# A change to a kernel

A Trainium2 kernel in Tile for eight cores. Each change is traced through the code before it is run; then its result is given, and at the end why.

## The inputs

From the reference program:

~~~python
kernel_name = 'mk_decoder_postln_d1_seqx_r4_3c1b0a'
~~~

The reference program's inputs, by name, type and shape, before any split over the cores:

~~~text
x: bfloat16 [16, 256, 256]
ctx_1024: bfloat16 [16, 256, 256]
L0_attn_Wq: bfloat16 [256, 256]
L0_attn_bq: bfloat16 [256]
L0_attn_Wk: bfloat16 [256, 256]
L0_attn_bk: bfloat16 [256]
L0_attn_Wv: bfloat16 [256, 256]
L0_attn_bv: bfloat16 [256]
L0_attn_Wo: bfloat16 [256, 256]
L0_attn_bo: bfloat16 [256]
L0_xattn_in_proj_w: bfloat16 [768, 256]
L0_xattn_in_proj_b: bfloat16 [768]
L0_xattn_out_proj_w: bfloat16 [256, 256]
L0_xattn_out_proj_b: bfloat16 [256]
L0_ffn_router_weight: bfloat16 [32, 256]
L0_ffn_router_bias: bfloat16 [32]
L0_ffn_gate_w: bfloat16 [32, 128, 256]
L0_ffn_up_w: bfloat16 [32, 128, 256]
L0_ffn_down_w: bfloat16 [32, 256, 128]
L0_ffn_shared_gate_w: bfloat16 [256, 256]
L0_ffn_shared_up_w: bfloat16 [256, 256]
L0_ffn_shared_down_w: bfloat16 [256, 256]
~~~

## The kernel

This version passes the check below.

~~~python
import concourse.bass as bass
import concourse.tile as tile
from concourse import mybir
BF = mybir.dt.bfloat16
HF = mybir.dt.float16
F32 = mybir.dt.float32
U32 = mybir.dt.uint32
A = mybir.AluOpType
AF = mybir.ActivationFunctionType
AX = mybir.AxisListType
EPS = 1e-5
ALWAYS = 12
STEPS = [12, 16, 20]
SIZES = [4, 4, 12]
LAG = 3
def input_shard_spec():
    s = (("core_a", "core_b", "hbm"), None, None)
    return {"x": s, "ctx_1024": s}
def kernel(tc, ins, outs):
    nc = tc.nc
    out = outs[0]
    mm = nc.tensor.matmul
    W = {k: ins["L0_" + k] for k in (
        "attn_Wq", "attn_bq", "attn_Wk", "attn_bk", "attn_Wv", "attn_bv", "attn_Wo", "attn_bo",
        "xattn_in_proj_w", "xattn_in_proj_b", "xattn_out_proj_w", "xattn_out_proj_b",
        "ffn_router_weight", "ffn_router_bias", "ffn_gate_w", "ffn_up_w", "ffn_down_w",
        "ffn_shared_gate_w", "ffn_shared_up_w", "ffn_shared_down_w")}
    with tc.sbuf_pool(name="const", bufs=1) as cp, \
         tc.sbuf_pool(name="work", bufs=2) as wp, \
         tc.psum_pool(name="ps", bufs=6) as pp, \
         tc.psum_pool(name="acc", bufs=1) as ap_:
        def T(shape, dt=BF, name=None):
            return cp.tile(shape, dt, name=name, tag=name)
        def PS(shape, dt=F32):
            return pp.tile(shape, dt, name="ps", tag="ps")
        xf = ins["x"][:, :, :].rearrange("b s d -> (b s) d")
        cf = ins["ctx_1024"][:, :, :].rearrange("b s d -> (b s) d")
        xT = T([128, 2, 512], name="xT")
        nc.sync.dma_start_transpose(xT[:], xf)
        wq = T([128, 2, 256], name="wq")
        wk = T([128, 2, 256], name="wk")
        wv = T([128, 2, 256], name="wv")
        bqc = T([128, 2], name="bqc")
        bkc = T([128, 2], name="bkc")
        bvc = T([128, 2], name="bvc")
        for t, k in ((wq, "attn_Wq"), (wk, "attn_Wk"), (wv, "attn_Wv")):
            nc.scalar.dma_start(out=t[:], in_=W[k][:, :].rearrange("(k p) d -> p k d", p=128))
        with nc.allow_non_contiguous_dma(reason="bias columns"):
            for t, k in ((bqc, "attn_bq"), (bkc, "attn_bk"), (bvc, "attn_bv")):
                nc.gpsimd.dma_start(out=t[:], in_=W[k][:].rearrange("(k p) -> p k", p=128))
        xn = T([128, 4, 256], name="xn")
        nc.gpsimd.dma_start(out=xn[:], in_=xf.rearrange("(t p) d -> p t d", p=128))
        bo_bc = T([128, 256], name="bo_bc")
        nc.gpsimd.dma_start(out=bo_bc[:], in_=W["attn_bo"][:].partition_broadcast(128))
        box_bc = T([128, 256], name="box_bc")
        nc.gpsimd.dma_start(out=box_bc[:], in_=W["xattn_out_proj_b"][:].partition_broadcast(128))
        rb_bc = T([128, 32], name="rb_bc")
        nc.gpsimd.dma_start(out=rb_bc[:], in_=W["ffn_router_bias"][:].partition_broadcast(128))
        bx = T([128, 6], name="bx")
        with nc.allow_non_contiguous_dma(reason="bias columns"):
            nc.gpsimd.dma_start(out=bx[:], in_=W["xattn_in_proj_b"][:].rearrange("(k p) -> p k", p=128))
        ctxT = T([128, 2, 512], name="ctxT")
        nc.sync.dma_start_transpose(ctxT[:], cf)
        wxT = T([128, 2, 768], name="wxT")
        nc.sync.dma_start_transpose(wxT[:], W["xattn_in_proj_w"][:, :])
        woT = T([128, 2, 256], name="woT")
        nc.sync.dma_start_transpose(woT[:], W["attn_Wo"][:, :])
        woxT = T([128, 2, 256], name="woxT")
        nc.sync.dma_start_transpose(woxT[:], W["xattn_out_proj_w"][:, :])
        ctxD = T([128, 2, 8, 2, 64], name="ctxD")
        for k in range(2):
            for h in range(2):
                nc.sync.dma_start(out=ctxD[:, k, :, h, :], in_=ctxT[:, k, :].rearrange("p (c q) -> p c q", c=8))
        rwT = T([128, 2, 32], name="rwT")
        nc.sync.dma_start_transpose(rwT[:], W["ffn_router_weight"][:, :])
        gT = T([128, 2, 34 * 128], name="gT")
        uT = T([128, 2, 34 * 128], name="uT")
        dT = T([128, 34, 256], name="dT")
        gw = W["ffn_gate_w"][:, :, :].rearrange("e i h -> (e i) h")
        uw = W["ffn_up_w"][:, :, :].rearrange("e i h -> (e i) h")
        dw = W["ffn_down_w"][:, :, :].rearrange("e h i -> (e h) i")
        nc.sync.dma_start_transpose(gT[:, :, 32 * 128:], W["ffn_shared_gate_w"][:, :])
        nc.sync.dma_start_transpose(uT[:, :, 32 * 128:], W["ffn_shared_up_w"][:, :])
        nc.sync.dma_start_transpose(dT[:, 32:34, :], W["ffn_shared_down_w"][:, :])
        for c in range(8):
            s = slice(c * 512, (c + 1) * 512)
            nc.sync.dma_start_transpose(gT[:, :, s], gw[s, :])
            nc.sync.dma_start_transpose(uT[:, :, s], uw[s, :])
            nc.sync.dma_start_transpose(dT[:, c * 4:(c + 1) * 4, :].rearrange("p e h -> p (e h)").unsqueeze(1), dw[c * 1024:(c + 1) * 1024, :])
        warm = T([128, 256], name="warm")
        nc.vector.memset(warm[:], 0.0)
        ident = T([128, 128], name="ident")
        nc.gpsimd.memset(ident[:], 1.0)
        nc.gpsimd.affine_select(out=ident[:], in_=ident[:], pattern=[[-1, 128]], compare_op=A.is_equal, fill=0.0, base=0, channel_multiplier=1)
        identh = T([128, 128], HF, name="identh")
        nc.gpsimd.tensor_copy(identh[:], ident[:])
        maskc = T([128, 8], F32, name="maskc")
        nc.vector.memset(maskc[:], 1.0)
        nc.gpsimd.affine_select(out=maskc[:], in_=maskc[:], pattern=[[-16, 8]], compare_op=A.is_ge, fill=0.0, base=0, channel_multiplier=1)
        nc.gpsimd.affine_select(out=maskc[:], in_=maskc[:], pattern=[[16, 8]], compare_op=A.is_ge, fill=0.0, base=15, channel_multiplier=-1)
        selh = T([128, 16, 64], name="selh")
        nc.gpsimd.memset(selh[:], 1.0)
        nc.gpsimd.affine_select(out=selh[:], in_=selh[:], pattern=[[-1, 16], [0, 64]], compare_op=A.is_equal, fill=0.0, base=0, channel_multiplier=1)
        half = T([128, 4], F32, name="half")
        nc.gpsimd.memset(half[:], -0.5)
        iota32 = T([128, 128], F32, name="iota32")
        nc.gpsimd.iota(iota32[:], pattern=[[1, 128]], base=0, channel_multiplier=0, allow_small_or_imprecise_dtypes=True)
        vbd = T([128, 8, 8, 34], name="vbd")
        nc.vector.memset(vbd[:], 0.0)
        nc.vector.memset(vbd[0:64, :, :, 16:17], 1.0)
        nc.vector.memset(vbd[64:128, :, :, 33:34], 1.0)
        revi = T([128, 32], F32, name="revi")
        nc.gpsimd.iota(revi[:], pattern=[[-1, 32]], base=31, channel_multiplier=0, allow_small_or_imprecise_dtypes=True)
        revc = T([128, 1], F32, name="revc")
        nc.gpsimd.iota(revc[:], pattern=[[0, 1]], base=31, channel_multiplier=-1, allow_small_or_imprecise_dtypes=True)
        ecol = T([128, 1], name="ecol")
        nc.vector.memset(ecol[:], 0.0)
        nc.gpsimd.iota(ecol[0:32, :], pattern=[[0, 1]], base=0, channel_multiplier=128, allow_small_or_imprecise_dtypes=True)
        onec = T([128, 128], name="onec")
        nc.vector.memset(onec[:], 1.0)
        negm = T([128, 4, 128], HF, name="negm")
        nc.vector.memset(negm[:], 0.0)
        wt = [T([128, 2, 128], name=f"wt{b}") for b in range(2)]
        mskb = [T([128, 2, 128], name=f"mskb{b}") for b in range(2)]
        tmpx = [T([128, 2, 36], F32, name=f"tmpx{b}") for b in range(2)]
        t8s = [T([128, 2, 8], F32, name=f"t8s{b}") for b in range(2)]
        gsx = [T([128, 2, 8], F32, name=f"gsx{b}") for b in range(2)]
        for b in range(2):
            nc.vector.memset(wt[b][:], 0.0)
            nc.vector.memset(mskb[b][:], 0.0)
            nc.vector.memset(tmpx[b][:], -1e30)
            nc.vector.memset(t8s[b][:], -1e30)
            nc.vector.memset(gsx[b][:], -1e30)
        onef = T([128, 64], F32, name="onef")
        nc.vector.memset(onef[:], 1.0)
        bxf = T([128, 6], F32, name="bxf")
        qb = T([128, 2], F32, name="qb")
        m_sb = T([128, 2, 256], HF, name="m_sb")
        c_sb = T([128, 2], F32, name="c_sb")
        wr = T([128, 2], HF, name="wr")
        rb1 = T([128, 4], F32, name="rb1")
        rbh = T([128, 4], F32, name="rbh")
        rbn = T([128, 4], F32, name="rbn")
        aT = T([128, 2, 512], HF, name="aT")
        g_sb = T([128, 2, 256], HF, name="g_sb")
        bvo = T([128, 256], F32, name="bvo")
        bvx = T([128, 256], F32, name="bvx")
        vw = T([128, 4, 256], HF, name="vw")
        xb = T([128, 4, 256], F32, name="xb")
        kT = T([128, 2, 512], name="kT")
        kbd = [T([128, 8, 8, 64], name=f"kbd{g}") for g in range(2)]
        x1 = T([128, 4, 256], F32, name="x1")
        x1b = T([128, 4, 256], HF, name="x1b")
        x1T = T([128, 2, 512], HF, name="x1T")
        x2b = T([128, 4, 256], HF, name="x2b")
        x2T = T([128, 2, 512], HF, name="x2T")
        qT = T([128, 2, 512], HF, name="qT")
        negmT = T([128, 512], HF, name="negmT")
        pX = T([128, 8, 512], HF, name="pX")
        oT = T([128, 2, 512], HF, name="oT")
        acc = [ap_.tile([128, 2, 256], F32, name=f"accps{b}") for b in range(2)]
        wtT = T([128, 512], name="wtT")
        perm = [T([128, 128], name=f"perm{b}") for b in range(2)]
        wps = [T([32, 256], name=f"wps{b}") for b in range(2)]
        wpd = [nc.dram_tensor(f"wpd{b}", [32, 256], BF, kind="Internal") for b in range(2)]
        steps_ = T([128, 8], F32, name="steps_")
        for i, v in enumerate(STEPS):
            nc.vector.memset(steps_[:, i:i + 1], v + 0.5)
        sizes_ = T([128, 8], F32, name="sizes_")
        for i, v in enumerate(SIZES):
            nc.vector.memset(sizes_[:, i:i + 1], float(v))
        ordi = [T([1, 36], mybir.dt.int32, name=f"ordi{b}") for b in range(2)]
        def wbc(b, p, n=1):
            if b == 0:
                v = kbd[p // 16][:].rearrange("p c h k -> p (c h k)")
                s = p % 16
            elif p < 16:
                v = pX[:].rearrange("p h t -> p (h t)").bitcast(BF)
                s = p
            else:
                v = (xb if p < 24 else x1)[:].rearrange("p t d -> p (t d)").bitcast(BF)
                s = p % 8
            return v.rearrange("p (e t) -> p e t", t=256)[:, s:s + n, :]
        def fill(n, keep=False):
            for _ in range(n):
                mm(acc[1][:, 0, :], lhsT=warm[:, 0:128], rhs=warm[:], start=not keep, stop=not keep, skip_group_check=True)
        def weights_self():
            pm = PS([128, 2, 256])
            for m in range(2):
                for k in range(2):
                    mm(pm[:, m, :], lhsT=wq[:, k, m * 128:(m + 1) * 128], rhs=wk[:, k, :], start=k == 0, stop=k == 1)
            nc.vector.tensor_copy(m_sb[:, 0, :], pm[:, 0, :])
            nc.scalar.copy(m_sb[:, 1, :], pm[:, 1, :])
            c_ps = PS([128, 8])
            for j, (wa, bc) in enumerate(((wk, bqc), (wq, bkc))):
                for m in range(2):
                    for k in range(2):
                        mm(c_ps[:, 2 * j + m:2 * j + m + 1], lhsT=wa[:, k, m * 128:(m + 1) * 128], rhs=bc[:, k:k + 1], start=k == 0, stop=k == 1)
            nc.vector.tensor_copy(c_sb[:], c_ps[:, 0:2])
            nc.vector.tensor_copy(wr[:], c_ps[:, 2:4])
            r_ps = PS([128, 4])
            for t in range(4):
                for k in range(2):
                    mm(r_ps[:, t:t + 1], lhsT=bqc[:, k:k + 1].to_broadcast([128, 128]), rhs=bkc[:, k:k + 1], start=k == 0, stop=False)
                for k in range(2):
                    mm(r_ps[:, t:t + 1], lhsT=xT[:, k, t * 128:(t + 1) * 128], rhs=wr[:, k:k + 1], start=False, stop=k == 1)
            nc.vector.tensor_copy(rb1[:], r_ps[:])
            nc.vector.tensor_scalar(rbh[:], r_ps[:], 0.5, None, A.mult)
            nc.vector.tensor_scalar(rbn[:], r_ps[:], -1.0, None, A.mult)
            for m in range(2):
                ps = PS([128, 512])
                for k in range(2):
                    mm(ps[:], lhsT=m_sb[:, k, m * 128:(m + 1) * 128], rhs=xT[:, k, :], start=k == 0, stop=k == 1)
                if m == 0:
                    nc.vector.tensor_scalar(aT[:, m, :], ps[:], c_sb[:, m:m + 1], None, A.add)
                else:
                    nc.scalar.activation(aT[:, m, :], ps[:], AF.Identity, bias=c_sb[:, m:m + 1])
        def weights_vw():
            pg = PS([128, 2, 256])
            for m in range(2):
                for k in range(2):
                    mm(pg[:, m, :], lhsT=wv[:, k, m * 128:(m + 1) * 128], rhs=woT[:, k, :], start=k == 0, stop=k == 1)
            nc.scalar.copy(g_sb[:], pg[:])
            ps = PS([128, 256])
            for k in range(2):
                mm(ps[:], lhsT=bvc[:, k:k + 1].to_broadcast([128, 128]), rhs=woT[:, k, :], start=k == 0, stop=k == 1)
            nc.vector.tensor_tensor(bvo[:], ps[:], bo_bc[:], A.add)
            nc.gpsimd.tensor_tensor(xb[:], xn[:], bvo[:].unsqueeze(1).to_broadcast([128, 4, 256]), A.add)
        def values_vw(b):
            ps = PS([128, 2, 256])
            for i in range(2):
                t = 2 * b + i
                for k in range(2):
                    mm(ps[:, i, :], lhsT=xT[:, k, t * 128:(t + 1) * 128], rhs=g_sb[:, k, :], start=k == 0, stop=k == 1)
            nc.scalar.copy(vw[:, 2 * b:2 * b + 2, :], ps[:])
        def keys(g):
            if g == 0:
                nc.vector.tensor_copy(bxf[:], bx[:])
                nc.vector.tensor_scalar(qb[:], bx[:, 0:2], 0.25, None, A.mult)
            ps = PS([128, 512])
            for k in range(2):
                mm(ps[:], lhsT=wxT[:, k, 256 + g * 128:256 + (g + 1) * 128], rhs=ctxT[:, k, :], start=k == 0, stop=k == 1)
            nc.scalar.activation(kT[:, g, :], ps[:], AF.Identity, bias=bxf[:, 2 + g:3 + g])
        def keys_bd(g, hs, act=False):
            for h in hs:
                o, i_, m_ = kbd[g][:, :, h, :], kT[:, g, :].rearrange("p (c q) -> p c q", c=8), maskc[:, h:h + 1]
                if act:
                    nc.scalar.activation(o, i_, AF.Copy, scale=m_)
                else:
                    nc.vector.tensor_scalar(o, i_, m_, None, A.mult)
        def bias_x():
            ps = PS([128, 256])
            for k in range(2):
                mm(ps[:], lhsT=bx[:, 4 + k:5 + k].to_broadcast([128, 128]), rhs=woxT[:, k, :], start=k == 0, stop=k == 1)
            nc.vector.tensor_tensor(bvx[:], ps[:], box_bc[:], A.add)
        def values_bd(c2):
            ps = PS([128, 2, 256])
            for j in range(2):
                c = c2 * 2 + j
                for k in range(2):
                    mm(ps[:, j, :], lhsT=ctxD[:, k, c, :, :].rearrange("p a b -> p (a b)"), rhs=wxT[:, k, 512:768], start=k == 0, stop=k == 1)
            for h in range(2):
                nc.scalar.copy(vbd[h * 64:(h + 1) * 64, c2 * 2:c2 * 2 + 2, :, h * 17:h * 17 + 16],
                    ps[h * 64:(h + 1) * 64, :, :].rearrange("p c (a h d) -> p c a h d", a=8, h=2)[:, :, :, h, :])
        def ln_stats(res, keep):
            st = wp.tile([128, 2, 6], F32, name="st", tag="st")
            mv = wp.tile([128, 2, 2], F32, name="mv", tag="mv", bufs=4)
            ve = wp.tile([128, 2], F32, name="ve", tag="ve")
            rs = wp.tile([128, 2], F32, name="rs", tag="rs", bufs=4)
            for i in range(2):
                nc.vector.bn_stats(st[:, i, :], res[:, i, :])
            for i in range(2):
                nc.vector.bn_aggr(mv[:, i, :], st[:, i, :])
            nc.vector.tensor_scalar(ve[:], mv[:, :, 1], EPS, None, A.add)
            nc.gpsimd.tensor_tensor(rs[:], ve[:], half[:, 0:2], A.pow)
            keep += [mv, rs]
        def to_T(dst, src, b):
            pst = PS([128, 2, 256], HF)
            for i in range(2):
                for k in range(2):
                    nc.tensor.transpose(pst[:, k, i * 128:(i + 1) * 128], src[:, 2 * b + i, k * 128:(k + 1) * 128], identh[:])
            nc.scalar.copy(dst[:, :, b * 256:(b + 1) * 256], pst[:])
        def batch(b):
            bs = slice(b * 256, (b + 1) * 256)
            z = PS([128, 2, 256])
            for i in range(2):
                t = 2 * b + i
                for k in range(2):
                    mm(z[:, i, :], lhsT=aT[:, k, t * 128:(t + 1) * 128], rhs=xT[:, k, bs], start=k == 0, stop=k == 1)
            yield "S"
            th1 = wp.tile([128, 2, 256], HF, name="th1", tag="th1")
            th2 = wp.tile([128, 2, 256], HF, name="th2", tag="th2")
            for i in range(2):
                nc.scalar.activation(th1[:, i, :], z[:, i, :], AF.Tanh, bias=rbh[:, 2 * b + i:2 * b + i + 1], scale=0.5)
            for i in range(2):
                nc.scalar.activation(th2[:, i, :], z[:, i, :], AF.Tanh, bias=rb1[:, 2 * b + i:2 * b + i + 1])
            tt = wp.tile([128, 2, 256], F32, name="tt", tag="tt")
            for i in range(2):
                nc.vector.scalar_tensor_tensor(tt[:, i, :], z[:, i, :], rbn[:, 2 * b + i:2 * b + i + 1], th1[:, i, :], A.max, A.add)
            yield "theta"
            nc.vector.scalar_tensor_tensor(tt[:], th2[:], 1.5, tt[:], A.mult, A.add)
            nm = wp.tile([128, 2], F32, name="nm", tag="nm")
            nc.vector.tensor_reduce(nm[:], tt[:], AX.X, A.max, negate=True)
            nm2 = wp.tile([128, 2], F32, name="nm2", tag="nm2")
            nc.vector.tensor_scalar(nm2[:], nm[:], 0.1, None, A.mult)
            p_sb = wp.tile([128, 2, 256], HF, name="p_sb", tag="p_sb")
            sm = wp.tile([128, 2], F32, name="sm", tag="sm")
            for i in range(2):
                nc.scalar.activation(p_sb[:, i, :], tt[:, i, :], AF.Exp, bias=nm2[:, i:i + 1], scale=0.1, accum_out=sm[:, i:i + 1])
            yield "exp"
            rc = wp.tile([128, 2], F32, name="rc", tag="rc")
            pst = PS([128, 2, 256], HF)
            for i in range(2):
                for j in range(2):
                    nc.tensor.transpose(pst[:, j, i * 128:(i + 1) * 128], p_sb[:, i, j * 128:(j + 1) * 128], identh[:])
            pT = wp.tile([128, 2, 256], HF, name="pT", tag="pT")
            nc.vector.tensor_copy(pT[:], pst[:])
            yield "pT"
            nc.vector.reciprocal(rc[:], sm[:])
            res = wp.tile([128, 2, 256], F32, name="res", tag="res")
            ps = PS([128, 2, 256])
            for i in range(2):
                for j in range(2):
                    mm(ps[:, i, :], lhsT=pT[:, j, i * 128:(i + 1) * 128], rhs=vw[:, 2 * b + j, :], start=j == 0, stop=j == 1)
            for i in range(2):
                nc.vector.scalar_tensor_tensor(res[:, i, :], ps[:, i, :], rc[:, i:i + 1], xb[:, 2 * b + i, :], A.mult, A.add)
            l1 = []
            ln_stats(res, l1)
            mv, rs = l1
            yield "ln1"
            nb = wp.tile([128, 1], F32, name="nb", tag="nb")
            nc.vector.scalar_tensor_tensor(nb[:], mv[:, 1, 0:1], -1.0, rs[:, 1:2], A.mult, A.mult)
            nc.vector.tensor_scalar(x1b[:, 2 * b, :], res[:, 0, :], mv[:, 0, 0:1], rs[:, 0:1], A.subtract, A.mult)
            nc.scalar.activation(x1b[:, 2 * b + 1, :], res[:, 1, :], AF.Identity, bias=nb[:], scale=rs[:, 1:2])
            to_T(x1T, x1b, b)
            yield "x1T"
            for i in range(2):
                nc.gpsimd.tensor_scalar(x1[:, 2 * b + i, :], res[:, i, :], mv[:, i, 0:1], rs[:, i:i + 1], A.subtract, A.mult)
            ps = PS([128, 2, 256])
            for g in range(2):
                for k in range(2):
                    mm(ps[:, g, :], lhsT=wxT[:, k, g * 128:(g + 1) * 128], rhs=x1T[:, k, bs], start=k == 0, stop=k == 1)
            for g in range(2):
                nc.scalar.activation(qT[:, g, bs], ps[:, g, :], AF.Identity, bias=qb[:, g:g + 1], scale=0.25)
            yield "q"
            for i in range(2):
                t = 2 * b + i
                for g in range(2):
                    ps = PS([128, 512])
                    for j in range(2):
                        c = 2 * t + j
                        mm(ps[j * 64:(j + 1) * 64, :], lhsT=qT[:, g, c * 64:(c + 1) * 64], rhs=kbd[g][:, c, :, :].rearrange("p h k -> p (h k)"), start=True, stop=True)
                    nc.vector.tensor_reduce(negm[:, t, g * 8:(g + 1) * 8], ps[:].rearrange("p (h k) -> p h k", h=8), AX.X, A.max, negate=True)
                if i == 0:
                    yield "max0"
            yield "max"
            pst = PS([128, 2, 128], HF)
            for i in range(2):
                nc.tensor.transpose(pst[:, i, :], negm[:, 2 * b + i, :], identh[:])
            nc.vector.tensor_copy(negmT[:, bs], pst[:].rearrange("p a b -> p (a b)"))
            nc.gpsimd.tensor_tensor(x1[:, 2 * b:2 * b + 2, :], x1[:, 2 * b:2 * b + 2, :], bvx[:].unsqueeze(1).to_broadcast([128, 2, 256]), A.add)
            yield "negmT"
            for hp2 in range(4):
                ps = PS([128, 2, 256])
                for a in range(2):
                    hp = 2 * hp2 + a
                    g, hh = hp // 4, hp % 4
                    for j in range(4):
                        c = 4 * b + j
                        mm(ps[:, a, j * 64:(j + 1) * 64], lhsT=kbd[g][:, c, 2 * hh:2 * hh + 2, :].rearrange("p h k -> p (h k)"), rhs=qT[:, g, c * 64:(c + 1) * 64], start=a == 0 and j == 0, stop=False, skip_group_check=True)
                for a in range(2):
                    hp = 2 * hp2 + a
                    mm(ps[:, a, :], lhsT=selh[:, 2 * hp:2 * hp + 2, :].rearrange("p h k -> p (h k)"), rhs=negmT[:, bs], start=False, stop=True, skip_group_check=True)
                nc.scalar.activation(pX[:, 2 * hp2:2 * hp2 + 2, bs], ps[:], AF.Exp)
                if hp2 == 1:
                    yield "pX0"
            yield "pX"
            o_sb = wp.tile([128, 2, 8, 2, 16], HF, name="o_sb", tag="o_sb")
            for i in range(2):
                t = 2 * b + i
                ps = PS([128, 8, 34])
                for j in range(2):
                    c = 2 * t + j
                    for hp in range(8):
                        mm(ps[j * 64:(j + 1) * 64, hp, :], lhsT=pX[:, hp, c * 64:(c + 1) * 64], rhs=vbd[:, c, hp, :], start=True, stop=True)
                p5 = ps[:].rearrange("p a (h d) -> p a h d", h=2)
                rcx = wp.tile([128, 8, 2], F32, name="rcx", tag="rcx")
                nc.vector.reciprocal(rcx[:].unsqueeze(3), p5[:, :, :, 16:17])
                nc.vector.tensor_tensor(o_sb[:, i], p5[:, :, :, 0:16], rcx[:].unsqueeze(3).to_broadcast([128, 8, 2, 16]), A.mult)
            yield "o"
            pst = PS([128, 2, 256], HF)
            for i in range(2):
                of = o_sb[:, i].rearrange("p a h d -> p (a h d)")
                for k in range(2):
                    nc.tensor.transpose(pst[:, k, i * 128:(i + 1) * 128], of[:, k * 128:(k + 1) * 128], identh[:])
            nc.scalar.copy(oT[:, :, bs], pst[:])
            yield "oT"
            ps = PS([128, 2, 256])
            for i in range(2):
                t = 2 * b + i
                for k in range(2):
                    mm(ps[:, i, :], lhsT=oT[:, k, t * 128:(t + 1) * 128], rhs=woxT[:, k, :], start=k == 0, stop=k == 1)
            res2 = wp.tile([128, 2, 256], F32, name="res2", tag="res2")
            nc.vector.tensor_tensor(res2[:], ps[:], x1[:, 2 * b:2 * b + 2, :], A.add)
            l2 = []
            ln_stats(res2, l2)
            mv, rs = l2
            yield "ln2"
            nb = wp.tile([128, 1], F32, name="nb", tag="nb")
            nc.vector.scalar_tensor_tensor(nb[:], mv[:, 1, 0:1], -1.0, rs[:, 1:2], A.mult, A.mult)
            nc.vector.tensor_scalar(x2b[:, 2 * b, :], res2[:, 0, :], mv[:, 0, 0:1], rs[:, 0:1], A.subtract, A.mult)
            nc.scalar.activation(x2b[:, 2 * b + 1, :], res2[:, 1, :], AF.Identity, bias=nb[:], scale=rs[:, 1:2])
            to_T(x2T, x2b, b)
            yield "x2T"
            ps = PS([128, 2, 32])
            for i in range(2):
                t = 2 * b + i
                for k in range(2):
                    mm(ps[:, i, :], lhsT=x2T[:, k, t * 128:(t + 1) * 128], rhs=rwT[:, k, :], start=k == 0, stop=k == 1)
            sc = wp.tile([128, 2, 32], F32, name="sc", tag="sc")
            nc.scalar.activation(sc[:], ps[:], AF.Exp, scale=-1.0)
            nc.vector.tensor_scalar(sc[:], sc[:], 1.0, None, A.add)
            nc.vector.reciprocal(sc[:], sc[:])
            sfc = wp.tile([128, 2, 32], F32, name="sfc", tag="sfc")
            nc.vector.tensor_tensor(sfc[:], sc[:], rb_bc[:].unsqueeze(1).to_broadcast([128, 2, 32]), A.add)
            yield "scores"
            m8 = wp.tile([128, 2, 4, 8], F32, name="m8", tag="m8")
            for i in range(2):
                for g in range(4):
                    nc.vector.max(m8[:, i, g, :], sfc[:, i, g * 8:(g + 1) * 8])
            yield ""
            gs = gsx[b]
            nc.vector.tensor_tensor(gs[:, :, 0:4], m8[:, :, :, 0], m8[:, :, :, 1], A.add)
            yield ""
            g8 = wp.tile([128, 2, 8], F32, name="g8", tag="g8")
            for i in range(2):
                nc.vector.max(g8[:, i, :], gs[:, i, :])
            yield ""
            tmp = tmpx[b]
            for i in range(2):
                nc.vector.scalar_tensor_tensor(tmp[:, i, 0:32].rearrange("p (g e) -> p g e", g=4), gs[:, i, 0:4].unsqueeze(2).to_broadcast([128, 4, 8]), g8[:, i, 1:2], sfc[:, i, :].rearrange("p (g e) -> p g e", g=4), A.is_ge, A.mult)
            yield ""
            t8 = wp.tile([128, 2, 8], F32, name="t8", tag="t8")
            for i in range(2):
                nc.vector.max(t8[:, i, :], tmp[:, i, 0:32])
            yield ""
            nc.vector.tensor_copy(t8s[b][:, :, 0:4], t8[:, :, 0:4])
            yield ""
            tr = wp.tile([128, 2, 36], F32, name="tr", tag="tr")
            for i in range(2):
                nc.vector.match_replace(tr[:, i, :], t8s[b][:, i, :], tmp[:, i, :], 1e30)
            yield ""
            nc.vector.tensor_scalar(mskb[b][:, :, 0:32], tr[:, :, 0:32], 1e30, None, A.is_ge)
            yield ""
            cp_ = PS([128, 40])
            for i in range(2):
                mm(cp_[:, 0:32], lhsT=onec[:], rhs=mskb[b][:, i, 0:32], start=i == 0, stop=i == 1)
            for i in range(2):
                mm(cp_[:, 32:33], lhsT=mskb[b][:, i, :], rhs=onec[:, 0:1], start=i == 0, stop=i == 1)
            sel = wp.tile([128, 2, 32], F32, name="sel", tag="sel")
            ssum = wp.tile([128, 2], F32, name="ssum", tag="ssum")
            for i in range(2):
                nc.vector.scalar_tensor_tensor(sel[:, i, :], tr[:, i, 0:32], 1e30, sc[:, i, :], A.is_ge, A.mult, accum_out=ssum[:, i:i + 1])
            yield ""
            nc.vector.tensor_scalar(ssum[:], ssum[:], 1e-20, 0.4, A.add, A.mult)
            yield ""
            key = wp.tile([128, 32], F32, name="key", tag="key")
            nc.vector.scalar_tensor_tensor(key[:], cp_[:, 0:32], 32.0, revi[:], A.mult, A.add)
            yield ""
            keyc = wp.tile([128, 1], F32, name="keyc", tag="keyc")
            nc.vector.scalar_tensor_tensor(keyc[:], cp_[:, 32:33], 32.0, revc[:], A.mult, A.add)
            yield ""
            act = wp.tile([128, 1], BF, name="act", tag="act")
            nc.vector.tensor_scalar(act[:], cp_[:, 32:33], 0.5, None, A.is_ge)
            yield ""
            rank = wp.tile([128, 1], F32, name="rank", tag="rank")
            junk = wp.tile([128, 32], F32, name="junk", tag="junk")
            nc.vector.scalar_tensor_tensor(junk[:], key[:], keyc[:], onec[:, 0:32], A.is_gt, A.mult, accum_out=rank[:])
            yield ""
            nc.vector.reciprocal(ssum[:], ssum[:])
            yield ""
            nc.vector.tensor_scalar(perm[b][:], iota32[:], rank[:], None, A.is_equal)
            yield ""
            op_ = PS([128, 40])
            mm(op_[:, 0:32], lhsT=ecol[:].to_broadcast([128, 128]), rhs=perm[b][:, 0:32], start=True, stop=True)
            mm(op_[:, 32:33], lhsT=act[:].to_broadcast([128, 128]), rhs=onec[:, 0:1], start=True, stop=True)
            nc.vector.tensor_tensor(wt[b][:, :, 0:32], sel[:], ssum[:].unsqueeze(2).to_broadcast([128, 2, 32]), A.mult)
            yield ""
            nc.vector.tensor_copy(ordi[b][:, 0:33], op_[0:1, 0:33])
            cntp = wp.tile([128, 1], F32, name="cntp", tag="cntp")
            junk2 = wp.tile([128, 3], F32, name="junk2", tag="junk2")
            nc.vector.scalar_tensor_tensor(junk2[:], steps_[:, 0:3], op_[:, 32:33], sizes_[:, 0:3], A.is_lt, A.mult, accum_out=cntp[:])
            nc.vector.tensor_scalar(ordi[b][:, 33:34], cntp[0:1, :], float(ALWAYS - LAG), None, A.add)
            yield ""
            pst = PS([128, 2, 128], BF)
            for i in range(2):
                nc.tensor.transpose(pst[:, i, :], wt[b][:, i, :], ident[:])
            nc.vector.tensor_copy(wtT[:, bs], pst[:].rearrange("p a b -> p (a b)"))
            yield ""
            pp2 = PS([128, 256])
            mm(pp2[:], lhsT=perm[b][:], rhs=wtT[:, bs], start=True, stop=True)
            nc.vector.tensor_copy(wps[b][:], pp2[0:32, :])
            nc.sync.dma_start(out=wpd[b][:, :], in_=wps[b][:])
            for q in range(0 if b else 2, 8):
                nc.sync.dma_start(out=wbc(b, q * 4, 4), in_=wpd[b][q * 4:(q + 1) * 4, :].partition_broadcast(128))
            yield ""
            yield "routed"
        dTf = dT[:].rearrange("p e h -> p (e h)")
        hds = [[T([128, 256], name=f"hd{b}_{j}") for j in range(4)] for b in range(2)]
        def gate_up(b, off, pcol, slot):
            bs = slice(b * 256, (b + 1) * 256)
            pg = PS([128, 2, 256])
            for j, wT in enumerate((gT, uT)):
                for k in range(2):
                    mm(pg[:, j, :], lhsT=wT[:, k, bass.ds(off, 128)], rhs=x2T[:, k, bs], start=k == 0, stop=k == 1)
            sg = wp.tile([128, 256], BF, name="sg", tag="sg", bufs=4)
            nc.scalar.activation(sg[:], pg[:, 0, :], AF.Silu)
            hd = hds[b][slot]
            if pcol is not None and (b == 1 or pcol >= 8):
                hw = wp.tile([128, 256], BF, name="hw", tag="hw", bufs=4)
                nc.vector.tensor_tensor(hw[:], sg[:], wbc(b, pcol)[:, 0, :], A.mult)
                sg = hw
            elif pcol is not None:
                pw = PS([128, 256])
                mm(pw[:], lhsT=perm[b][:, pcol:pcol + 1].to_broadcast([128, 128]), rhs=wtT[:, bs], start=True, stop=True)
                hw = wp.tile([128, 256], BF, name="hw", tag="hw", bufs=4)
                nc.vector.tensor_tensor(hw[:], sg[:], pw[:], A.mult)
                sg = hw
            nc.vector.tensor_tensor(hd[:], sg[:], pg[:, 1, :], A.mult)
        def down(b, off2, slot, first=False):
            for i in range(2):
                mm(acc[b][:, i, :], lhsT=hds[b][slot][:, i * 128:(i + 1) * 128], rhs=dTf[:, bass.ds(off2, 256)], start=first and i == 0, stop=False, skip_group_check=True)
        why = "a permutation of the expert numbers, computed on this core"
        PE = mybir.EngineType.PE
        pends = [[], []]
        st_ = [{}, {}]
        def push(b, off, off2, pcol, slot):
            gate_up(b, off, pcol, slot)
            pends[b].append((off2, slot))
            if len(pends[b]) > 3:
                pop(b)
        def pop(b):
            off2, slot = pends[b].pop(0)
            down(b, off2, slot, first=isinstance(off2, int) and off2 == 32 * 256)
        def shared(b, last):
            for s in range(2):
                gate_up(b, (32 + s) * 128, None, s)
                pends[b].append(((32 + s) * 256, s))
            if last:
                while pends[0] or pends[1]:
                    pop(0 if pends[0] else 1)
        def load(ap, hi, engines):
            _, v = nc.values_load_multi_w_load_instructions(ap, engines=engines, min_val=0, max_val=hi, skip_runtime_bounds_check_because=why)
            return v
        def loads(b):
            st_[b]["n"] = load(ordi[b][0:1, 32:33], 32, (PE, mybir.EngineType.Activation, mybir.EngineType.DVE))[0]
            st_[b]["m"] = load(ordi[b][0:1, 33:34], 32 - LAG, (PE,))[0]
        def group(b, p0, hook=None):
            offs = load(ordi[b][0:1, p0:p0 + 4], 31 * 128, (PE,))
            for q in range(4):
                push(b, offs[q], offs[q] * 2, p0 + q, (p0 + q) % 4)
                if hook is not None:
                    hook()
        def rest(b):
            last = load(ordi[b][0:1, bass.ds(st_[b]["m"], LAG)], 31 * 128, (PE,))
            last = [(o, o * 2) for o in last]
            for p0, size in zip(STEPS, SIZES):
                with tc.If(st_[b]["n"] > p0):
                    for p1 in range(p0, p0 + size, 4):
                        offs = load(ordi[b][0:1, p1 - 4 * (p1 == p0):p1 + 4], 31 * 128, (PE,))
                        if p1 == p0:
                            pends[b][:] = [(offs[4 - LAG + q] * 2, (p0 - LAG + q) % 4) for q in range(LAG)]
                        for q in range(4):
                            push(b, offs[q - 4], offs[q - 4] * 2, p1 + q, (p1 + q) % 4)
            pends[b][:] = [(last[q][1], (q - LAG) % 4) for q in range(LAG)]
        def residual(b):
            for i in range(2):
                mm(acc[b][:, i, :], lhsT=identh[:], rhs=x2b[:, 2 * b + i, :], start=False, stop=True, skip_group_check=True)
        mine = T([128, 2, 2, 256], name="mine")
        every = [T([128, 8, 512], name=f"every{b}") for b in range(2)]
        of = out[:, :, :].rearrange("(r b) s d -> r b s d", r=8).rearrange("r b (t p) d -> p r b t d", p=128)
        def finish(b):
            st = wp.tile([128, 2, 6], F32, name="st", tag="st")
            mv = wp.tile([128, 2, 2], F32, name="mv", tag="mv", bufs=4)
            ve = wp.tile([128, 2], F32, name="ve", tag="ve")
            rs = wp.tile([128, 2], F32, name="rs", tag="rs", bufs=4)
            for i in range(2):
                nc.vector.bn_stats(st[:, i, :], acc[b][:, i, :])
                yield
            for i in range(2):
                nc.vector.bn_aggr(mv[:, i, :], st[:, i, :])
            nc.vector.tensor_scalar(ve[:], mv[:, :, 1], EPS, None, A.add)
            nc.gpsimd.tensor_tensor(rs[:], ve[:], half[:, 0:2], A.pow)
            yield
            if b:
                nb = wp.tile([128, 1], F32, name="nb", tag="nb")
                nc.vector.scalar_tensor_tensor(nb[:], mv[:, 1, 0:1], -1.0, rs[:, 1:2], A.mult, A.mult)
                nc.scalar.activation(mine[:, b, 1, :], acc[b][:, 1, :], AF.Identity, bias=nb[:], scale=rs[:, 1:2])
                nc.vector.tensor_scalar(mine[:, b, 0, :], acc[b][:, 0, :], mv[:, 0, 0:1], rs[:, 0:1], A.subtract, A.mult)
            else:
                for i in range(2):
                    nc.vector.tensor_scalar(mine[:, b, i, :], acc[b][:, i, :], mv[:, i, 0:1], rs[:, i:i + 1], A.subtract, A.mult)
                    yield
        def exchange(b):
            return tc.collective(replica_groups=[list(range(8))], shared_outs=[every[b][:]], sems=1)
        def send(b, cc):
            (recv,) = cc.sems
            cc.remote_dma_broadcast_einops(every[b][:], mine[:, b, :, :].rearrange("p t d -> p (t d)"), remote_sem=recv, repeat="R p f -> S p R f")
            cc.wait_inc(recv, 16, acquire=[every[b][:]])
        def store(b):
            for r in range(8):
                eng = nc.sync if b == 0 or r % 2 else nc.scalar
                eng.dma_start(out=of[:, r, b], in_=every[b][:, r, :].rearrange("p (t d) -> p t d", t=2))
        E = mybir.EngineType
        with tc.manual_schedule(engines={E.PE, E.Activation, E.DVE, E.Pool}):
            fill(13)
            weights_self()
            its = [batch(b) for b in range(2)]
            def run(b, upto):
                while next(its[b]) != upto:
                    pass
            keys(0)
            run(0, "S")
            run(1, "S")
            keys_bd(0, range(8))
            run(0, "theta")
            run(1, "theta")
            keys(1)
            weights_vw()
            fill(8)
            run(0, "exp")
            values_vw(0)
            fill(8)
            run(1, "exp")
            values_vw(1)
            keys_bd(1, range(4), True)
            run(0, "pT")
            fill(3)
            run(1, "pT")
            fill(3)
            run(0, "ln1")
            values_bd(0)
            run(1, "ln1")
            values_bd(1)
            fill(8)
            run(0, "x1T")
            fill(3)
            run(1, "x1T")
            fill(3)
            keys_bd(1, range(4, 8))
            run(0, "q")
            run(1, "q")
            for s in ("max0", "max"):
                for b in range(2):
                    run(b, s)
                    values_bd(2 + b) if s == "max" else None
            bias_x()
            fill(6)
            for s in ("negmT", "pX0", "pX"):
                run(0, s)
                run(1, s)
            for s, f in (("o", 2), ("oT", 3), ("ln2", 10), ("x2T", 4)):
                run(0, s)
                fill(f)
                run(1, s)
                fill(f)
            run(0, "scores")
            run(1, "scores")
            shared(0, False)
            shared(1, False)
            def step(b, n=1):
                for _ in range(n):
                    if next(its[b], None) is None:
                        return
            live = [0, 1]
            s = 0
            while live:
                for b in list(live):
                    if next(its[b]) == "routed":
                        live.remove(b)
                if s == 1:
                    while pends[0] or pends[1]:
                        pop(0 if pends[0] else 1)
                elif s < 11:
                    fill(2, s > 1)
                s += 1
            loads(0)
            for p0 in range(0, ALWAYS, 4):
                group(0, p0)
            loads(1)
            rest(0)
            fin = [finish(b) for b in range(2)]
            def tail0():
                if pends[0]:
                    pop(0)
                    if not pends[0]:
                        residual(0)
                else:
                    next(fin[0], None)
            with exchange(0) as cc:
                for p0 in range(0, ALWAYS, 4):
                    group(1, p0, tail0)
                send(0, cc)
            store(0)
            with exchange(1) as cc:
                rest(1)
                while pends[1]:
                    pop(1)
                residual(1)
                for _ in fin[1]:
                    pass
                send(1, cc)
            store(1)
~~~

## The check

Each version is built for the chip and then run in the instruction-level simulator with its race detector on. The run must end, and the outputs must be finite and agree with the reference within bounds. A version can fail by a data race, a semaphore race, a deadlock, NaN or inf, wrong values, a read of memory that it has not written, or a refusal by the build. The simulator fills memory that was never written with NaN and refuses most reads of bytes that still belong to an earlier tile. Tile gives a tile its slot at its first write; tiles of one tag take their slots in the order in which the code first writes them, while other ready work may be reordered; a deadlock over slots is found when the kernel is built.

## Change 1, to the kernel above

~~~diff
--- before.py
+++ after.py
@@ -492,6 +492,7 @@
             nc.vector.scalar_tensor_tensor(junk2[:], steps_[:, 0:3], op_[:, 32:33], sizes_[:, 0:3], A.is_lt, A.mult, accum_out=cntp[:])
             nc.vector.tensor_scalar(ordi[b][:, 33:34], cntp[0:1, :], float(ALWAYS - LAG), None, A.add)
             yield ""
+            yield "ordered"
             pst = PS([128, 2, 128], BF)
             for i in range(2):
                 nc.tensor.transpose(pst[:, i, :], wt[b][:, i, :], ident[:])
@@ -555,8 +556,13 @@
         def loads(b):
             st_[b]["n"] = load(ordi[b][0:1, 32:33], 32, (PE, mybir.EngineType.Activation, mybir.EngineType.DVE))[0]
             st_[b]["m"] = load(ordi[b][0:1, 33:34], 32 - LAG, (PE,))[0]
+        ahead = {}
+        def ahead_load(b, p0):
+            ahead[b, p0] = load(ordi[b][0:1, p0:p0 + 4], 31 * 128, (PE,))
         def group(b, p0, hook=None):
-            offs = load(ordi[b][0:1, p0:p0 + 4], 31 * 128, (PE,))
+            if (b, p0) not in ahead:
+                ahead_load(b, p0)
+            offs = ahead[b, p0]
             for q in range(4):
                 push(b, offs[q], offs[q] * 2, p0 + q, (p0 + q) % 4)
                 if hook is not None:
@@ -565,7 +571,7 @@
             last = load(ordi[b][0:1, bass.ds(st_[b]["m"], LAG)], 31 * 128, (PE,))
             last = [(o, o * 2) for o in last]
             for p0, size in zip(STEPS, SIZES):
-                with tc.If(st_[b]["n"] > p0):
+                with tc.If(st_[b]["n"] > p0, preferred_fallthrough_block=False if size > 4 else None):
                     for p1 in range(p0, p0 + size, 4):
                         offs = load(ordi[b][0:1, p1 - 4 * (p1 == p0):p1 + 4], 31 * 128, (PE,))
                         if p1 == p0:
@@ -619,74 +625,72 @@
             def run(b, upto):
                 while next(its[b]) != upto:
                     pass
+            def step(b, n=1):
+                for _ in range(n):
+                    if next(its[b], "end") in ("routed", "ordered", "end"):
+                        return
             keys(0)
             run(0, "S")
+            weights_vw()
+            keys_bd(0, range(4))
+            run(0, "theta")
+            values_vw(0)
             run(1, "S")
-            keys_bd(0, range(8))
-            run(0, "theta")
+            fill(4)
+            run(0, "exp")
+            keys_bd(0, range(4, 8))
+            fill(4)
+            run(0, "pT")
             run(1, "theta")
             keys(1)
-            weights_vw()
-            fill(8)
-            run(0, "exp")
-            values_vw(0)
-            fill(8)
+            values_vw(1)
+            run(0, "ln1")
             run(1, "exp")
-            values_vw(1)
             keys_bd(1, range(4), True)
-            run(0, "pT")
-            fill(3)
+            fill(6)
+            run(0, "x1T")
+            keys_bd(1, range(4, 8))
             run(1, "pT")
-            fill(3)
-            run(0, "ln1")
+            run(0, "q")
             values_bd(0)
+            run(0, "max0")
+            bias_x()
             run(1, "ln1")
+            run(0, "max")
             values_bd(1)
-            fill(8)
-            run(0, "x1T")
-            fill(3)
             run(1, "x1T")
-            fill(3)
-            keys_bd(1, range(4, 8))
-            run(0, "q")
+            run(0, "negmT")
             run(1, "q")
-            for s in ("max0", "max"):
-                for b in range(2):
-                    run(b, s)
-                    values_bd(2 + b) if s == "max" else None
-            bias_x()
-            fill(6)
-            for s in ("negmT", "pX0", "pX"):
-                run(0, s)
+            run(0, "pX0")
+            run(1, "max0")
+            run(0, "pX")
+            run(0, "o")
+            run(1, "max")
+            run(0, "oT")
+            run(1, "negmT")
+            run(0, "ln2")
+            values_bd(2)
+            run(1, "pX0")
+            run(0, "x2T")
+            run(1, "pX")
+            run(0, "scores")
+            values_bd(3)
+            for s in ("o", "oT", "ln2", "x2T", "scores"):
+                step(0, 3)
                 run(1, s)
-            for s, f in (("o", 2), ("oT", 3), ("ln2", 10), ("x2T", 4)):
-                run(0, s)
-                fill(f)
-                run(1, s)
-                fill(f)
-            run(0, "scores")
-            run(1, "scores")
+                fill(2)
             shared(0, False)
             shared(1, False)
-            def step(b, n=1):
-                for _ in range(n):
-                    if next(its[b], None) is None:
-                        return
-            live = [0, 1]
-            s = 0
-            while live:
-                for b in list(live):
-                    if next(its[b]) == "routed":
-                        live.remove(b)
-                if s == 1:
-                    while pends[0] or pends[1]:
-                        pop(0 if pends[0] else 1)
-                elif s < 11:
-                    fill(2, s > 1)
-                s += 1
+            step(0, 40)
+            while pends[0] or pends[1]:
+                pop(0 if pends[0] else 1)
             loads(0)
+            ahead_load(0, 0)
+            step(0, 40)
             for p0 in range(0, ALWAYS, 4):
-                group(0, p0)
+                group(0, p0, lambda: step(1, 2))
+            step(1, 40)
+            step(1, 40)
             loads(1)
             rest(0)
             fin = [finish(b) for b in range(2)]
~~~

### Trace

1. The diff, hunk by hunk.
 - `yield "ordered"` goes into `batch`, after the write of `ordi[b][:, 33:34]` and before the weight transposes.
 - `ahead` and `ahead_load` split the PE register load of `ordi[b][0:1, p0:p0 + 4]` out of `group`.
 - `tc.If` gets `preferred_fallthrough_block=False if size > 4 else None`.
 - `step` moves up and now stops at "routed", "ordered" or "end".
 - The two batches become skewed: batch 0 runs ahead, its routing overlaps batch 1's attention, and batch 1's routing overlaps `group(0, ...)`. Touched: tags "ps" (6 banks) and the two-buffer work tags, `acc[1]` through `fill`, `kbd`, `vbd`, `vw`, `bvx`, `ordi`, and the reused `wbc` memory.

2. Do the `run` calls meet the yields in order? A missed label would exhaust the generator. The labels are S, theta, exp, pT, ln1, x1T, q, max0, max, negmT, pX0, pX, o, oT, ln2, x2T, scores. New calls for batch 0 follow exactly this list. For batch 1 they run S through pX, then the loop gives o, oT, ln2, x2T, scores. Every label is met once.

3. Count the routing steps after "scores": m8 1, gs 2, g8 3, tmp 4, t8 5, t8s 6, match_replace 7, mskb 8, cp_/sel 9, ssum 10, key 11, keyc 12, act 13, rank 14, reciprocal 15, perm 16, op_/wt 17, ordi 18, "ordered" 19, wtT 20, DMAs 21, "routed" 22. Five calls `step(0, 3)` reach 15. `step(0, 40)` then runs 16 to 19 and returns. So `ordi[0]` is complete, columns 0:33 and 33:34, before `loads(0)` and `ahead_load(0, 0)`. The second `step(0, 40)` runs 20 to 22. Nothing is loaded before it is written.

4. Batch 1 in `group(0, p0, lambda: step(1, 2))`: twelve pushes, one hook each. Hooks 1 to 9 cover steps 1 to 18. Hook 10 meets "ordered" and returns at once, hook 11 does 20 and 21, hook 12 meets "routed". The two later `step(1, 40)` get "end" from the default of `next`. `loads(1)` follows, with `ordi[1]` written in hook 9. Closed.

5. Producers before moved readers.
 - `values_vw(0)` needs `g_sb`: `weights_vw()` stands two calls earlier. `run(0, "ln1")` needs `vw` tiles 0 and 1 plus `xb`, both issued. `values_vw(1)` precedes `run(1, "ln1")`.
 - `kbd[0]` heads 0-3 and 4-7, and `kbd[1]` heads 0-3 and 4-7, are all written before `run(0, "max0")`. `keys(1)` comes before both halves for g = 1, and `bxf` comes from `keys(0)`.
 - `vbd`: batch 0's "o" reads c = 0..3, written by `values_bd(0)` and `values_bd(1)`. Batch 1 reads c = 4..7, written by `values_bd(2)` after ln2 of batch 0 and `values_bd(3)` before the loop that reaches `run(1, "o")`.
 - `bvx`: `bias_x()` comes before `run(0, "max")`, hence before "negmT" of either batch.

6. Is the reuse of `kbd` for batch 0's broadcast weights too early now? Step 21 of batch 0 writes `wbc(0, q * 4, 4)` for q = 2..7, that is `kbd[0]` slots 8-15 and all of `kbd[1]`. Batch 1 reads `kbd` last in "pX". Step 21 falls in the second `step(0, 40)`, after `run(1, "scores")`, so all those reads precede it in the code and Tile orders the DMA after them. Batch 1's step 21 overwrites `pX`, `xb` and `x1`; their last readers are "o", "ln1" and "ln2" of both batches, all issued before. `group(0)` reads `kbd` only for columns 8 to 11 and uses `perm[0]` with `wtT[:, 0:256]` for 0 to 7; both are written by step 20.

7. Could the longer-lived PSUM tiles starve "ps"? Tiles that cross yields are `z` and `cp_`; `op_` lives from 17 to 18.
 - z of batch 1 spans "S" to "theta": between lie only batch 0's one `pst`.
 - z of batch 0 spans two tiles of `weights_vw`.
 - `cp_` of batch 0 is written at step 9 (third `step(0, 3)`) and last read at 13 (fifth); between come one tile in ln2 and one in x2T of batch 1.
 - `cp_` of batch 1 is written in hook 5 and read last in hook 7; pushes 6 and 7 each take `pg` and `pw`, four tiles. That is five at most even under strict rotation, of six.
 - `op_` of batch 1 starts and ends inside hook 9.
 No tile waits for a release that stands later in the code.

8. Work tags with two buffers: each routing and attention tag is written once per batch, so two generations fit. "rcx" and "nb" are written more often, but their uses end in the same step. In `ln_stats`, "st" and "ve" also end at once. "mv" and "rs" have four: ln1 and ln2 of two batches, and `finish` comes long after ln1's last reads. Closed.

9. `acc[1]`: can a `fill` wipe partial sums? The last `fill(2)` is in the scores loop. The pops that start real sums come after `shared` and the first `step(0, 40)`, and no fill follows. The first down has `start=first and i == 0`. The Trainium skill's PSUM page says such a matmul clears the bits of the whole bank in the quadrants it writes, so columns 256-511 are then overwritten and stale fill data does not count. The `keep` form is simply no longer used.

10. `hds` slots: `shared` leaves slots 0 and 1 pending, all popped before `group(0, 0)` writes slot 0. `x2T` for both batches exists by then. After the three groups, three entries remain, so `rest(0)` and `tail0` see what they saw before.

11. Registers: `ahead` keeps four PE values from before batch 0's last steps into `group(0, 0)`. `ordi[0]` is not rewritten, so the values cannot go stale. The dict also holds the other groups' values; whether that prolongs a register is not shown. The fallthrough keyword alters which side of the branch is laid out next, by its name; its acceptance is not visible in these lines.

12. Weighing: each moved reader has its producer ahead of it and no slot cycle appears. The riskiest new access is batch 0's DMA into `kbd`, closed by `run(1, "scores")` before the second `step(0, 40)`. Residual doubt lies in register pressure and the branch keyword. The forecast is a pass.

Verdict before the run: it passes the check (chance of passing: 84 in 100).

### Result

The version passed the check.

## Why change 1 passed

A near version read memory that it had not written, or went out of bounds:

~~~text
concourse.bass_interp.WorkerFailure: Worker process crashed during simulation: 1 (exit code 1), 2 (exit code 1), 3 (exit code 1), 4 (exit code 1), 5 (exit code 1), 6 (exit code 1), 7 (exit code 1), 8 (exit code 1)
Worker 1 raised RuntimeError: Attempt to read data for sbuf tensor bvx_241 (id: 62) accessed memory that's uninitialized
(The other workers' errors are in this exception's `raised`, and on stderr.)
~~~

From that version to this one:

~~~diff
--- before.py
+++ after.py
@@ -655,4 +655,5 @@
             values_bd(0)
             run(0, "max0")
+            bias_x()
             run(1, "ln1")
             run(0, "max")
@@ -664,5 +665,4 @@
             run(1, "max0")
             run(0, "pX")
-            bias_x()
             run(0, "o")
             run(1, "max")
~~~

The place easiest to break is the write of `bvx` in `bias_x()` against its read in `batch`. That read stands just before `yield "negmT"`: `nc.gpsimd.tensor_tensor(x1[:, 2 * b:2 * b + 2, :], ..., bvx[:]..., A.add)`. It is therefore issued by the `run` call that reaches "negmT", first by `run(0, "negmT")`. In this version `bias_x()` follows `run(0, "max0")`, so `nc.vector.tensor_tensor(bvx[:], ps[:], box_bc[:], A.add)` is traced with four calls between it and the `run(0, "negmT")` that issues that read, and Tile makes the Pool read wait for the Vector write.

The near version called `bias_x()` only after `run(0, "pX")`. There `run(0, "negmT")` traced the read first, with no earlier writer to depend on, and the simulator stopped on `bvx_241` as uninitialized. The message names exactly that tensor. The rule, from the code and the message, is that a producer must stand before its reader in traced order; Tile orders the accesses it is given and does not move a later write ahead of an earlier read.

The other moved producers (`xb`, `g_sb`, `vw`, `kbd`, `vbd`, `ordi`) also stand before their first readers, and the reuse of `kbd` by batch 0's weight DMAs is issued after `run(1, "scores")`.

On a chip. No chip run of this version is shown, and a pass in the simulator leaves that open.

The trace in hindsight. The forecast was right. Step 5 decided it: it put `bias_x()` ahead of "negmT" of either batch, the very order the near version lacked, though the last step named the `kbd` DMA as the riskier access.

Step 7's "between lie only batch 0's one `pst`" holds: between `run(1, "S")` and the end of `run(1, "theta")` batch 0's "exp" and "pT" run, which take that one `pst`, and `fill` uses `acc[1]`. Its "z of batch 0 spans two tiles of `weights_vw`" also holds. Step 5 is false in one count that decides nothing: `weights_vw()` stands three calls before `values_vw(0)`, with `keys_bd(0, range(4))` and `run(0, "theta")` between them, not two.

Steps 11 and 12 left register pressure and the fallthrough keyword open; the pass settles both for the build and the simulator.

To carry over. When stages of two generators are re-interleaved, find for each helper that fills a shared constant the yield segment that first reads it, and check that the helper's call stands before the `run` that enters that segment.
